# A change to a kernel

A Trainium2 kernel in raw Bass. Each change is traced through the code before it is run; then its result is given, and at the end why.

## The inputs

From the reference program:

~~~python
kernel_name = 'mk_conv_preact_d2_conv_nchw384_34d6cf'
~~~

The reference program's inputs, by name, type and shape:

~~~text
x: float32 [8, 384, 64, 64]
L0_conv_Wq: float32 [384, 384]
L0_conv_bq: float32 [384]
L0_conv_Wk: float32 [384, 384]
L0_conv_bk: float32 [384]
L0_conv_Wv: float32 [384, 384]
L0_conv_bv: float32 [384]
L0_conv_Wfc: float32 [384, 384]
L0_conv_bfc: float32 [384]
L1_conv_fft_filter: float32 [384, 8, 5]
L1_conv_w_in: float32 [384, 384]
L1_conv_w_dw: float32 [384, 1, 3, 3]
L1_conv_w_out: float32 [384, 192]
~~~

## The kernel

This version passes the check below. Parts that the changes do not touch are left out, as marked.

~~~python
import math
import numpy as np
import concourse.bass as bass
from concourse import mybir
from contextlib import ExitStack
B, C, H, W = 8, 384, 64, 64
NTOK = H * W
P = 128
KB = C // P
CHUNK = 512
NCH = NTOK // CHUNK
ROWS = CHUNK // W
TPC = CHUNK // P
NT = NCH * TPC
HEADS, HD = 6, 64
HALF = C // 2
ROT = HALF // 2
GROUP = C // 32
# ... lines 19 to 31 stand in the diff
GBLOCKS = [(k, m) for m in range(KB) for k in range(KB) if abs(k - m) <= 1]
def rotary_tables():
    inv = (np.float32(1.0) / np.float32(THETA) ** (np.arange(0, HALF, 2, dtype=np.float32) / np.float32(HALF))).astype(np.float32)
    part = np.arange(P)
    rows = (np.arange(NT)[None, :] * (P // W) + part[:, None] // W).astype(np.float32)
# ... lines 37 to 46 left out
def patch_basis():
# ... lines 48 to 50 left out
    for u in range(n):
        for v in range(n // 2 + 1):
# ... lines 53 to 62 left out
            for f in (np.cos(ang), np.sin(ang)):
                norm = np.sqrt((f ** 2).sum())
# ... lines 65 to 94 left out
def build_program(nc, x, wqkv_t, bqk, bv, wfc_t, bfc, filt, w_in_t, w_dw, w_out_t,
                  cos_h, sin_h, cs_w, mats, gavg, rowpick, out, images=B):
# ... lines 97 to 99 left out
    x_v = x.rearrange("b (k p) (c n) -> b p k c n", p=P, n=CHUNK)
    out_v = out.rearrange("b (k p) (c n) -> b p k c n", p=P, n=CHUNK)
    x1_dram = nc.dram_tensor("x1_scratch", (images, C, NTOK), fp32, kind="Internal").ap()
    x1_v = x1_dram.rearrange("b (k p) (c n) -> b p k c n", p=P, n=CHUNK)
    ctx = ExitStack()
    with ctx:
        def sb(name, shape, dt=fp32):
            return ctx.enter_context(nc.sbuf_tensor(name, shape, dt))
        def sem(name):
            return ctx.enter_context(nc.semaphore(name))
        t_cosh = sb("t_cosh", [P, NT, ROT])
        t_sinh = sb("t_sinh", [P, NT, ROT])
        t_csw = sb("t_csw", [P, 2, ROT])
        t_mats = sb("t_mats", [P, 5, P])
        ident, headmask, phi, phi_t, sel = (t_mats[:, j, :] for j in range(5))
# ... lines 115 to 126 left out
        wdw = sb("wdw", [P, KB, TAPS])
        wout_hi = sb("wout_hi", [P, 2, C], fp32r)
        wout_lo = sb("wout_lo", [P, 2, C], fp32r)
        g_hi = sb("g_hi", [P, CHUNK], fp32r)
# ... lines 131 to 137 stand in the diff
        dev = sb("dev", [P, 2, KB])
        gmean = sb("gmean", [P, 2, KB])
        gvar = sb("gvar", [P, 2, KB])
        gstd = sb("gstd", [P, 2, KB])
# ... lines 142 to 148 left out
        q_all = big[:, 0:NT * C].rearrange("p (t c) -> p t c", c=C)
# ... lines 150 to 163 left out
        (kvfix, kdiag, kv_t), (qt_lo, ), (xa, ) = overlay(
            [("kvfix", [P, KB, P], fp32), ("kdiag", [P, KB, P], fp32), ("kv_t", [P, KB, P], fp32)],
            [("qt_lo", [P, 2, KB, CHUNK], fp32r)],
            [("xa", [P, 2, KB, CHUNK], fp32)])
# ... lines 168 to 175 left out
        bank = [ctx.enter_context(nc.psum_tensor(f"bank{j}", [P, 512], fp32)) for j in range(8)]
        KVB = 6
        ABANK = ((0, 1, 2), (3, 4, 7))
        DFTB, INVB, OUTB = 2, 3, 4
        ACCB = (6, 7, 5)
# ... lines 181 to 189 left out
        s_xa = [sem(f"s_xa{j}") for j in range(2)]
# ... lines 191 to 217 left out
        s_res = sem("s_res")
# ... lines 219 to 226 left out
        s_img = sem("s_img")
        s_brd = sem("s_brd")
        s_tap = sem("s_tap")
        s_padd = sem("s_padd")
        s_ptap = sem("s_ptap")
        s_dw = sem("s_dw")
        s_gel = sem("s_gel")
        s_gate = sem("s_gate")
        s_rnd = sem("s_rnd")
        s_rest = sem("s_rest")
        s_past = sem("s_past")
        AHEAD = {s_lo: 6, s_xfree: 2, s_rope: 2, s_v: 2, s_kv: 2, s_tp: 6, s_ql: 2, s_qnp: 1, s_res: 6, s_t: 2,
                 s_dft: 2, s_f: 2, s_inv: 2, s_img: 2, s_x1s: 2, s_out: 6, s_elu: 2, s_qn: 1,
                 s_gate: 2, s_gel: 2, s_rest: 2, s_st[0]: 16, s_st[1]: 16}
# ... lines 241 to 243 left out
        def within(edge, a, b, off=0):
            return edge is None or a <= edge + off < b
        def chunk_of(view, i, c):
            return view[ds(i, 1), :, :, ds(c, 1), :].rearrange("b p k c n -> (b p) k (c n)")
        SPLIT = [(0, HALF, HD ** -0.5), (HALF, 2 * HALF, 1.0), (2 * HALF, 3 * HALF, HD ** -0.5),
                 (3 * HALF, 4 * HALF, 1.0), (4 * HALF, 6 * HALF, 1.0)]
        TG = 2
        NCST = 7
        def slot_of(q):
# ... lines 253 to 263 stand in the diff
            def first_load(c):
                sp.dma_start(first_x[:, c], x_v[0, :, :, c, :]).then_inc(s_first[c], 16)
            sp.dma_start(w_raw[:, :, :], wqkv_t.rearrange("(k p) n -> p k n", p=P)).then_inc(s_raw, 16)
            for c in range(3):
                first_load(c)
            sp.wait_ge(s_split, 1)
            sp.dma_start(w_raw[:, 0, C:3 * C], bqk[0:1, :].to_broadcast([P, 2 * C])).then_inc(s_raw, 16)
            sp.dma_start(w_raw[:, :, 0:C], w_in_t.rearrange("(k p) n -> p k n", p=P)).then_inc(s_raw, 16)
            for dst, src in ((t_mats, mats), (t_gavg, gavg), (t_rowpick, rowpick), (bfc_c, bfc), (wdw, w_dw),
                             (wout_raw, w_out_t)):
                sp.dma_start(dst[:], src).then_inc(s_cst, 16)
            sp.wait_ge(s_init, 1)
            sp.dma_start(fsel[0:filt.shape[0], :], filt).then_inc(s_cst, 16)
            for c in range(3, NCH):
                first_load(c)
            for c in range(2):
                sp.dma_start(xa[:, c], x_v[0, :, :, c, :]).then_inc(s_xa[c], 16)
            for dst, src in ((t_csw, cs_w), (t_cosh, cos_h), (t_sinh, sin_h)):
                sp.dma_start(dst[:], src).then_inc(s_tab, 16)
            sp.dma_start(bv_bc[:], bv[0:1, :].to_broadcast([P, C])).then_inc(s_late, 16)
            sp.dma_start(wfc[:], wfc_t.rearrange("(k p) n -> p k n", p=P)).then_inc(s_late, 16)
            def wait(sem, value):
                sp.wait_ge(sem, value)
                sp.sem_inc(s_past, 1)
            for i in range(images):
                def load_next(c, h, par):
                    wait(s_stat, i * 8 + c + (NCH - 1))
                    wait(s_st[par], (i * 8 + 1) * 16)
                    sp.dma_start(xr[:, par], chunk_of(x_v, (i + 1) & (images - 1), c)).then_inc(s_xr[par], 16)
                load_next(0, 0, 0)
                load_next(1, 0, 1)
                def load_a(c, h, edge, par):
                    wait(s_lo, (i * 16 + c) * 3 + 9)
                    sp.dma_start(xa[:, par], chunk_of(x_v, i, c + 2)).then_inc(s_xa[par], 16)
                    load_next(c + 2, h + 1, par)
                steps(NCH - 2, load_a)
                def part_b(c, h, edge, par):
                    if within(edge, 0, NCH, -2):
                        wait(s_res, (i * 16 + c) * 3 + 3)
                        sp.dma_start(chunk_of(x1_v, i, c - 2), xr[:, par]).then_inc(s_st[par], 16)
                    if within(edge, 0, NCH):
                        wait(s_x1s, i * 8 + c + 1)
                        wait(s_st[par], (i * 8 + h + 1) * 16)
                        if edge in (0, 1):
                            wait(s_stat, i * 8 + c + (2 * NCH - 1))
                        sp.dma_start(xr[:, par], chunk_of(x_v, i, c)).then_inc(s_xr[par], 16)
                steps(NCH + 2, part_b)
                wait(s_x1s, i * 8 + (NCH + 2))
                def load_c(c, h, par):
                    wait(s_lo, (i * 16 + c + NCH) * 3 + 3)
                    wait(s_st[par], (i * 8 + h + 2) * 16)
                    sp.dma_start(xa[:, par], chunk_of(x1_v, i, c)).then_inc(s_xa[par], 16)
                for u in range(2):
                    wait(s_out, (i * 16 + (NCH - 1 + u)) * 3 + 6)
                    load_c(u, 0, u)
# ... lines 319 to 327 stand in the diff
                        sp.dma_start(chunk_of(out_v, i, c - 2), xr[:, par]).then_inc(s_st[par], 16)
                    if within(edge, 0, NCH):
                        wait(s_st[par], (i * 8 + h + 5) * 16)
# ... lines 331 to 337 stand in the diff
            nc.gpsimd.memset(fsel[:], 0.0)
            nc.gpsimd.memset(ones_f[:], 1.0)
            nc.gpsimd.memset(vt[:, :, :, P:P + 1], 1.0)
# ... lines 341 to 343 left out
            def low_part(m, k, par, patches=False):
                gp.wait_ge(s_hi, m * 3 + (k + 1))
                dst, src, hi = x_lo[:, par, k], xa[:, par, k], x_hi[:, par, k].bitcast(fp32)
                if patches:
                    dst, hi = (ap.rearrange("p (w r s) -> p w r s", r=ROWS, s=16) for ap in (dst, hi))
                    src = by_patches(src)
                nc.gpsimd.tensor_tensor(dst, src, hi, ALU.subtract).then_inc(s_lo, 1)
# ... lines 351 to 357 left out
            for i in range(images):
                rotated_sum(i * NT, 0)
                def part_a(c, h, edge, par):
                    T = (i * 8 + c) * 4
                    for j in range(TPC):
                        if j < KB and within(edge, 0, NCH, 1):
                            low_part(i * 16 + c + 1, j, 1 - par)
                        if j < TPC - 1 or within(edge, 0, NCH, 1):
# ... lines 366 to 369 left out
                def times_ksum(c, par):
                    n = i * 8 + c
                    gp.wait_ge(s_tp, n * 3 + 3)
                    nc.gpsimd.tensor_tensor(qn[:, par], q_all[:, ds(c * 4, 4), :],
                                            kbc[:, :].unsqueeze(1).to_broadcast([P, TPC, C]), ALU.mult)\
                        .then_inc(s_prod, 1)
                gp.wait_ge(s_tp, i * NCH * 3 + 3)
                nc.gpsimd.tensor_tensor(qn[:, 0, 0:TG], q_all[:, 0:TG, :],
                                        kbc[:, :].unsqueeze(1).to_broadcast([P, TG, C]), ALU.mult).then_inc(s_prod, 1)
                def part_b(c, h, edge, par):
# ... lines 380 to 382 left out
                    nc.gpsimd.tensor_tensor(qn[:, par, 0:TG].rearrange("p t (h d) -> p (t h) d", d=HD),
                                            q_all[:, ds(c * 4, TG), :].rearrange("p t (h d) -> p (t h) d", d=HD),
                                            nrm[:, 0:TG * HEADS].unsqueeze(2).to_broadcast([P, TG * HEADS, HD]), ALU.mult)\
                        .then_inc(s_qnp, 1)
                    if within(edge, 0, NCH, 1):
# ... lines 388 to 397 left out
                def add_product(c, q):
                    n = i * 8 + c
                    gp.wait_ge(s_tap, n * POOL_TAPS + (q + 1))
                    if q > 1:
                        gp.wait_ge(s_padd, n * (POOL_TAPS - 1) + (q - 1))
                    nc.gpsimd.tensor_tensor(prod[:, 0], prod[:, 0], prod[:, slot_of(q)], ALU.add).then_inc(s_padd, 1)
                def part_c(c, h, edge, par):
# ... lines 405 to 411 stand in the diff
        @block.scalar
        def _(act):
            act.wait_ge(s_init, 1)
            def normalise(loads, par):
                act.wait_ge(s_xa[par], loads * 16)
                for k in range(KB):
                    nc.scalar.activation(xa[:, par, k], xa[:, par, k], ACT.Identity, bias=shift[:, 1, k:k + 1],
                                         scale=rstd[:, 1, k:k + 1]).then_inc(s_nrm, 1)
            def high_part(m, par, patches=False):
                act.wait_ge(s_xfree, m + 1)
                for k in range(KB):
                    act.wait_ge(s_nrm, m * 3 + (k + 1))
                    dst, src = x_hi[:, par, k], xa[:, par, k]
                    if patches:
                        dst, src = dst.rearrange("p (w r s) -> p w r s", r=ROWS, s=16), by_patches(src)
                    nc.scalar.activation(dst, src, ACT.Copy).then_inc(s_hi, 1)
# ... lines 428 to 441 left out
            for i in range(images):
                tile_a(i * NT, 0)
                def part_a(c, h, edge, par):
                    T = (i * 8 + c) * 4
                    for j in range(TPC):
                        if j == 0 and within(edge, 0, NCH, 1):
                            high_part(i * 16 + c + 1, 1 - par)
                        if j < TPC - 1 or within(edge, 0, NCH, 1):
# ... lines 450 to 471 left out
                def copy_img(T, c, j):
                    act.wait_ge(s_inv, T + 3)
                    dst = filt_img[:, :, ds(c * ROWS + 1, ROWS), 1 + 16 * j:17 + 16 * j]
                    src = bank[INVB][:, 0:C].rearrange("p (k r s) -> p k r s", k=KB, s=16)
                    nc.scalar.activation(dst, src, ACT.Copy).then_inc(s_img, 1)
                def gelu(c, last):
                    n = i * 8 + c
                    act.wait_ge(s_gate, n * 2 + 2)
                    act.wait_ge(s_dw, dw_count(i, c, (8, 2), last))
                    nc.scalar.activation(gel[HD:P, 1], bank[ACCB[2]][0:HD, :], ACT.Gelu).then_inc(s_gel, 1)
                    act.wait_ge(s_dw, dw_count(i, c, (8, 0), last))
                    nc.scalar.activation(gel[:, 0], bank[ACCB[0]][:, :], ACT.Gelu).then_inc(s_gel, 1)
                def round_gated(c):
# ... lines 485 to 488 left out
                    nc.scalar.activation(g_half[0:HD, :], bank[ACCB[2]][HD:P, :], ACT.Copy).then_inc(s_rnd, 1)
                    act.wait_ge(s_gate, n * 2 + 4)
                    nc.scalar.activation(g_hi[:, :], bank[ACCB[1]][:, :], ACT.Copy).then_inc(s_rnd, 1)
                def product(c, q, first=False):
                    n = i * 8 + c
                    if q == 0:
                        act.wait_ge(s_img, n * 4 + 6)
                        if not first:
                            act.wait_ge(s_dw, dw_count(i, c - 1, (6, 2)))
                    if q != slot_of(q):
                        act.wait_ge(s_padd, n * (POOL_TAPS - 1) + slot_of(q))
                    nc.scalar.activation(prod[:, slot_of(q)].rearrange("p (r s) -> p r s", s=W),
                                         filt_img[:, 2, ds(c * ROWS + q // 3, ROWS), q % 3:q % 3 + W], ACT.Copy,
                                         scale=wdw[:, 2, q:q + 1]).then_inc(s_tap, 1)
# ... lines 503 to 507 left out
                def part_c(c, h, edge, par):
                    T = (i * 8 + c) * 4
                    tile, conv, gated = (within(edge, 0, NCH, -d) for d in range(3))
# ... lines 511 to 515 left out
                    if gated:
# ... lines 517 to 525 left out
                    if gated:
# ... lines 527 to 531 left out
                    if tile:
                        copy_t(T + 3, 1)
                        if within(edge, 0, NCH, 1) and edge != 0:
                            normalise(i * 8 + 5 + h + par, 1 - par)
# ... lines 536 to 542 stand in the diff
                steps(NCH + 2, part_c)
        @block.vector
        def _(dve):
            dve.wait_ge(s_init, 1)
# ... lines 547 to 555 left out
            def split(hi, lo, raw, scale):
                link(nc.vector.tensor_scalar(hi, raw, scale, None, ALU.mult))
                return nc.vector.scalar_tensor_tensor(lo, raw, scale, hi.bitcast(fp32), ALU.mult, ALU.subtract)
# ... lines 559 to 572 left out
            nc.vector.tensor_scalar(wout_lo[HD:P, 1], wout_hi[HD:P, 1].bitcast(fp32), 0.0, None, ALU.mult)
            for a, b, scale in SPLIT[:4]:
# ... lines 575 to 577 left out
                link(nc.vector.tensor_scalar(tmp, tmp, t_rowpick[:, 1:2], None, ALU.mult))
                ins = nc.vector.scalar_tensor_tensor(hi, hi.bitcast(fp32), t_rowpick[:, 0:1], tmp, ALU.mult, ALU.add)
# ... lines 580 to 582 left out
            def group_norm(f):
# ... lines 584 to 598 left out
                nxt(nc.vector.tensor_tensor(newt[:, :, :], dev[:, :, :], dev[:, :, :], ALU.mult), 3)
# ... lines 600 to 604 left out
                nxt(nc.vector.tensor_tensor(newt[:, :, :], rstd[:, :, :], rstd[:, :, :], ALU.mult), 7)
                nxt(nc.vector.tensor_tensor(newt[:, :, :], newt[:, :, :], gvar[:, :, :], ALU.mult), 8)
                nxt(nc.vector.tensor_scalar(newt[:, :, :], newt[:, :, :], -0.5, 1.5, ALU.mult, ALU.add), 9)
                nxt(nc.vector.tensor_tensor(rstd[:, :, :], rstd[:, :, :], newt[:, :, :], ALU.mult), 10)
                nxt(nc.vector.scalar_tensor_tensor(shift[:, :, :], gmean[:, :, :], -1.0, rstd[:, :, :], ALU.mult, ALU.mult), 11)
# ... lines 610 to 617 stand in the diff
                dve.wait_ge(s_xa[par], loads * 16)
                for k in range(KB):
                    nc.vector.tensor_scalar(xa[:, par, k], xa[:, par, k], gmean[:, s, k:k + 1],
                                            rstd[:, s, k:k + 1], ALU.subtract, ALU.mult).then_inc(s_nrm, 1)
            def rope(T, tile, p2):
                wide = [P, 2, ROT, 2]
                dve.wait_ge(s_elu, T + 1)
                tabs = [(t_cosh[:, ds(tile, 1), :].rearrange("p a f -> p (a f)"),
                         t_sinh[:, ds(tile, 1), :].rearrange("p a f -> p (a f)")),
                        (t_csw[:, 0, :], t_csw[:, 1, :])]
                for b in range(2):
                    dve.wait_ge(s_qkv, T * 3 + (b + 1))
                    src = bank[ABANK[p2][b]][:, 0:C].rearrange("p (s f r) -> p s f r", s=2, r=2)
                    for dst, tab in zip((t1, t2), tabs[b]):
                        ins = nc.vector.tensor_tensor(dst[:, p2, b].rearrange("p s (f r) -> p s f r", r=2), src,
                                                      tab.unsqueeze(1).unsqueeze(3).to_broadcast(wide), ALU.mult)
                ins.then_inc(s_rope, 1)
            def elu(T, tile, p2):
# ... lines 636 to 638 left out
                for s, dst in enumerate((qdst, kt[:, p2].rearrange("p (b f) -> p b f", b=2))):
                    ins = nc.vector.scalar_tensor_tensor(dst, t2[:, p2, :, s], 1.0, t1[:, p2, :, s], ALU.min, ALU.add)
# ... lines 641 to 644 left out
            rope(0, 0, 0)
            for i in range(images):
                def part_a(c, h, edge, par):
                    T = (i * 8 + c) * 4
                    if within(edge, 0, NCH, 1):
                        normalise(0, i * 8 + 1 + h + par, 1 - par)
                    for j in range(TPC):
# ... lines 652 to 657 left out
                        if j < TPC - 1 or within(edge, 0, NCH, 1):
                            rope(T + j + 1, c * 4 + (j + 1), (j + 1) % 2)
# ... lines 660 to 662 left out
                dve.wait_ge(s_kv, i * NT + (NT + 2))
# ... lines 664 to 666 left out
                for j in range(KB):
                    ins = nc.vector.tensor_scalar(kdiag[:, j], ident, ksum[:, j:j + 1], None, ALU.mult)
                ins.then_inc(s_kd, 1)
                dve.wait_ge(s_late, 32)
                for j in range(KB):
                    ins = nc.vector.scalar_tensor_tensor(kvfix[:, j], bv_bc[:, j * P:(j + 1) * P], ksum[:, j:j + 1],
                                                         kvp[:, j, 0:P], ALU.mult, ALU.add)
                ins.then_inc(s_kd, 1)
                dve.wait_ge(s_kd, i * 5 + 3)
                nc.vector.tensor_tensor(kvfix[:, :, :], kvfix[:, :, :], headmask.unsqueeze(1).to_broadcast([P, KB, P]),
                                        ALU.mult).then_inc(s_kd, 1)
                def divide_q(c, par):
# ... lines 679 to 689 left out
                    nc.vector.tensor_tensor(by_head[:, TG * HEADS:],
                                            q_all[:, ds(c * 4 + TG, TPC - TG), :].rearrange("p t (h d) -> p (t h) d", d=HD),
                                            nrm[:, TG * HEADS:].unsqueeze(2).to_broadcast([P, (TPC - TG) * HEADS, HD]),
                                            ALU.mult).then_inc(s_qn, 1)
                def low_q(c, par, blocks=range(KB)):
                    for j in blocks:
# ... lines 696 to 706 stand in the diff
                        else:
                            ins = nc.vector.tensor_tensor(xr[:, par, m], ps, xr[:, par, m], ALU.add)
                        ins.then_inc(s_res, 1)
                dve.wait_ge(s_ka, i * 5 + 1)
                dve.wait_ge(s_elu, i * NT + (NT + 2))
                nc.vector.tensor_tensor(qn[:, 0, TG:TPC], q_all[:, TG:TPC, :],
                                        kbc[:, :].unsqueeze(1).to_broadcast([P, TPC - TG, C]), ALU.mult).then_inc(s_kd, 1)
# ... lines 714 to 720 left out
                def part_b(c, h, edge, par):
                    if within(edge, 0, NCH, 1):
                        divide_q(c + 1, 1 - par)
                    if edge == NCH:
                        for m in range(KB):
                            residual(i * 16 + c - 1, i * 12 + 4 + h + par, 1 - par, True, blocks=(m,))
                            dve.wait_ge(s_res, (i * 16 + c) * 3 + (m + 4))
# ... lines 728 to 730 left out
                    if within(edge, 0, NCH, -1):
                        residual(i * 16 + c - 1, i * 12 + 4 + h + par, 1 - par, True)
                    if within(edge, 0, NCH, 1):
                        low_q(c + 1, 1 - par, (0, 1))
                    if within(edge, 0, NCH, -1):
                        dve.wait_ge(s_res, (i * 16 + c) * 3 + 6)
# ... lines 737 to 740 left out
                    if within(edge, 0, NCH, 1):
# ... lines 742 to 744 left out
                def times_filter(T, p2):
                    dve.wait_ge(s_dft, T + 3)
                    dve.wait_ge(s_inv, T + 1)
                    nc.vector.tensor_tensor(gb[:, p2], bank[DFTB][:, 0:C], fsel[:, :], ALU.mult).then_inc(s_f, 1)
                ORDER = [(dy, dx) for dy in (-1, 0, 1) for dx in (-1, 0, 1)]
                def tap(c, q, k, last=False):
                    n = i * 8 + c
                    dy, dx = ORDER[q]
# ... lines 753 to 763 stand in the diff
                    nc.vector.scalar_tensor_tensor(dst, src, wdw[:, k, q:q + 1], so_far, ALU.mult, ALU.add)\
                        .then_inc(s_dw, 1)
                def gate_narrow(c, last):
                    n = i * 8 + c
                    dve.wait_ge(s_dw, dw_count(i, c, (8, 2), last))
                    dve.wait_ge(s_gel, n * 2 + 3)
                    b = bank[ACCB[2]][HD:P, :]
# ... lines 771 to 777 stand in the diff
                def rest_narrow(c):
                    dve.wait_ge(s_rnd, (i * 8 + c) * 2 + 1)
                    nc.vector.tensor_tensor(g_half[HD:P, :], bank[ACCB[2]][HD:P, :], g_half[HD:P, :].bitcast(fp32),
                                            ALU.subtract).then_inc(s_rest, 1)
                def rest_wide(c):
                    dve.wait_ge(s_rnd, (i * 8 + c) * 2 + 2)
                    nc.vector.tensor_tensor(g_lo[:, :], bank[ACCB[1]][:, :], g_hi[:, :].bitcast(fp32), ALU.subtract)\
                        .then_inc(s_rest, 1)
                normalise(1, i * 8 + 5, 0)
                for k in range(KB):
                    dve.wait_ge(s_hi, (i * 16 + NCH) * 3 + (k + 1))
                    nc.vector.tensor_tensor(x_lo[:, 0, k].rearrange("p (w r s) -> p w r s", r=ROWS, s=16), by_patches(xa[:, 0, k]),
# ... lines 790 to 792 left out
                dve.wait_ge(s_brd, i + 1)
                def part_c(c, h, edge, par):
                    T = (i * 8 + c) * 4
# ... lines 796 to 825 stand in the diff
                    if tile:
                        times_filter(T + 1, 1)
                    if conv:
                        tap(c - 1, 3, 0)
                    if gated:
                        rest_narrow(c - 2)
                        rest_wide(c - 2)
                    if conv:
                        tap(c - 1, 4, 0)
                    if tile:
                        times_filter(T + 2, 0)
                    if conv:
# ... lines 838 to 857 stand in the diff
            pe.wait_ge(s_init, 1)
            pe.wait_ge(s_cst, NCST * 16)
            nc.tensor.matmul(bank[6][:, 0:C], sel, fsel[:, :], start=True, stop=True).then_inc(s_filter, 1)
            def keep_warm(n, free):
                for _ in range(n):
                    nc.tensor.matmul(bank[free][:, :], win_hi[:, 0, 0:P], w_hi[:, 0, 0:CHUNK], start=True, stop=True)
            def group_avg(f, n_warm=0, free=0):
                for step, (wait, src) in enumerate(((1, lambda k: mv[:, :, k, 0]), (4, lambda k: dev[:, :, k]))):
                    if step == 1:
                        keep_warm(n_warm, free)
                    pe.wait_ge(s_gs, f * 11 + wait)
                    for m in range(KB):
                        ks = [k for k, mm in GBLOCKS if mm == m]
                        for k in ks:
                            ins = nc.tensor.matmul(bank[7][:, 2 * m:2 * m + 2], t_gavg[:, GBLOCKS.index((k, m)), :], src(k),
# ... lines 873 to 876 left out
            def split_product(dst, hi, lo, whi, wlo, m=None, first=True):
                for k in range(KB):
                    if m is not None:
                        pe.wait_ge(s_hi, m * 3 + (k + 1))
                    nc.tensor.matmul(dst, hi(k), whi(k), start=first and k == 0, stop=False)
                    nc.tensor.matmul(dst, hi(k), wlo(k), start=False, stop=False)
                for k in range(KB):
                    if m is not None:
# ... lines 885 to 896 stand in the diff
                        nc.tensor.matmul(dst, ones_r[:, :], qkbias[:, cols], start=True, stop=False)
                    ins = split_product(dst, lambda k: x_hi[:, par, k, tok], lambda k: x_lo[:, par, k, tok],
                                        lambda k: w_hi[:, k, cols], lambda k: w_lo[:, k, cols],
                                        m if j == 0 and b == 0 else None, first=(b == 2))
                    ins.then_inc(s_qkv, 1)
            def add_kv(T, j, first=False, last=False, frees=False):
# ... lines 903 to 905 left out
                for k in range(KB):
                    ins = nc.tensor.matmul(bank[KVB][:, k * (P + 1):(k + 1) * (P + 1)], kt[:, p2, k * P:(k + 1) * P],
                                           vt[:, p2, k, :], start=(first and k == 0), stop=last, skip_group_check=True)
                    if frees and k == 0:
                        ins.then_inc(s_xfree, 1)
                ins.then_inc(s_kv, 1)
# ... lines 912 to 923 stand in the diff
                    if within(edge, 0, NCH, 1):
                        project(T + 4, m + 1, 1 - par, 0)
                    if edge == NCH - 1:
                        keep_warm(4, 5)
                    add_kv(T + 2, 2)
                    if within(edge, 0, NCH, 1):
                        project(T + 5, m + 1, 1 - par, 1)
                    if edge == NCH - 1:
                        keep_warm(6, 5)
                    add_kv(T + 3, 3, last=(edge == NCH - 1))
                steps(NCH, part_a)
                keep_warm(4, 5)
                pe.wait_ge(s_kd, i * 5 + 2)
                nc.tensor.matmul(bank[0][:, 0:C], ones_f[:, :], kdiag[:, :, :], start=True, stop=True).then_inc(s_kp, 1)
                keep_warm(2, 5)
                pe.wait_ge(s_kd, i * 5 + 4)
                for j in range(KB):
                    ins = nc.tensor.transpose(bank[1][:, j * P:(j + 1) * P], kvfix[:, j], ident)
# ... lines 942 to 946 left out
                def transpose_q(c, par, blocks=range(KB)):
# ... lines 948 to 950 left out
                    for j in blocks:
                        pe.wait_ge(s_ql, n * 3 + (j + 1))
                        for u in range(TPC):
                            ins = nc.tensor.transpose(bank[(par + j) % 2][:, u * P:(u + 1) * P],
                                                      qn[:, par, u, j * P:(j + 1) * P], ident)
                        ins.then_inc(s_tp, 1)
                keep_warm(10, 5)
# ... lines 958 to 961 left out
                def part_b(c, h, edge, par):
                    r = (i * 16 + c) * 3
                    for m in range(KB):
                        if m == KB - 1 and within(edge, 0, NCH, 1):
                            transpose_q(c + 1, 1 - par)
                        pe.wait_ge(s_res, r + (m + 1))
                        dst = bank[2 + 3 * par + m][:, :]
                        cols = slice(m * P, (m + 1) * P)
                        for j in range(KB):
                            if m == 0:
                                pe.wait_ge(s_qt, (i * 8 + c) * 3 + (j + 1))
                            nc.tensor.matmul(dst, mout_hi[:, j, cols], qt_hi[:, par, j], start=(j == 0), stop=False)
                            nc.tensor.matmul(dst, mout_lo[:, j, cols], qt_hi[:, par, j], start=False, stop=False)
                        for j in range(KB):
                            if m == 0:
                                pe.wait_ge(s_ql, (i * 8 + c) * 3 + (j + 3))
                            ins = nc.tensor.matmul(dst, mout_hi[:, j, cols], qt_lo[:, par, j], start=False, stop=(j == KB - 1))
                        ins.then_inc(s_out, 1)
                steps(NCH, part_b)
                keep_warm(14, 0)
                group_avg(i + 1, 6, 0)
                keep_warm(10, 0)
                pe.wait_ge(s_split, 3)
                pe.wait_ge(s_res, i * 48 + (3 * NCH + 6))
                def t_tile(T, m, par, j):
                    p2 = j % 2
                    pe.wait_ge(s_t, T + 1)
                    pix = slice(j * P, (j + 1) * P)
                    split_product(bank[p2][:, 0:C], lambda k: x_hi[:, par, k, pix], lambda k: x_lo[:, par, k, pix],
                                  lambda k: win_hi[:, k], lambda k: win_lo[:, k], m if j == 0 else None).then_inc(s_tm, 1)
                def dft_tile(T, j):
                    p2 = j % 2
                    pe.wait_ge(s_t, T + 3)
                    pe.wait_ge(s_f, T + 2)
                    nc.tensor.matmul(bank[DFTB][:, 0:C], phi, tb[:, p2], start=True, stop=True).then_inc(s_dft, 1)
                def inverse_tile(T, j, frees=False):
                    p2 = j % 2
                    pe.wait_ge(s_f, T + 3)
                    pe.wait_ge(s_img, T + 2)
                    for k in range(KB):
                        ins = nc.tensor.matmul(bank[INVB][:, k * P:(k + 1) * P], gb[:, p2, k * P:(k + 1) * P], phi_t,
                                               start=True, stop=True)
# ... lines 1004 to 1013 stand in the diff
                    nc.tensor.matmul(dst, wout_hi[:, 0, cols], g_lo[:, :], start=False, stop=False)
                    nc.tensor.matmul(dst, wout_hi[:, 1, cols], g_half[:, :], start=False, stop=False)
                    nc.tensor.matmul(dst, wout_lo[:, 1, cols], g_half[:, :], start=False, stop=True).then_inc(s_out, 1)
                def taps(c, k, n_taps=PE_TAPS):
                    n = i * 8 + c
                    pe.wait_ge(s_img, n * 4 + 6)
                    if k == 0:
                        pe.wait_ge(s_gel, n * 2 + 2)
# ... lines 1022 to 1028 stand in the diff
                def part_c(c, h, edge, par):
                    T = (i * 8 + c) * 4
                    m = i * 16 + c + NCH
                    tile, prod = within(edge, 0, NCH), within(edge, 0, NCH, -2)
                    conv = within(edge, 0, NCH - 1, -1)
                    last = edge == NCH + 1
                    if edge == NCH:
# ... lines 1036 to 1074 stand in the diff
    import concourse.bacc as bacc
    from concourse.bass_utils import run_bass_kernel_spmd
    a = np.asarray
    images = x.shape[0]
# ... lines 1079 to 1084 left out
    arrays = {
        "x": a(x).reshape(images, C, NTOK),
# ... lines 1087 to 1100 left out
    out = nc.dram_tensor("out", (images, C, NTOK), mybir.dt.float32, kind="ExternalOutput").ap()
    build_program(nc, **aps, out=out, images=images)
    r = run_bass_kernel_spmd(nc, [arrays], core_ids=[0])
    return r.results[0]["out"].reshape(images, C, H, W)
~~~

## The check

Each version is built for the chip and then run in the instruction-level simulator with its race detector on. The run must end, and the outputs must be finite and agree with the reference within bounds. A version can fail by a data race, a semaphore race, a deadlock, NaN or inf, wrong values, a read of memory that it has not written, or a refusal by the build. The simulator fills memory that was never written with NaN and refuses most reads of bytes that still belong to an earlier tile.

## Change 1, to the kernel above

~~~diff
--- before.py
+++ after.py
@@ -19,13 +19,15 @@
 PATCH = 8
 HP, WP = H + 2, W + 2
 TAPS = 9
-PE_TAPS, PE_BLOCKS, PE_LAST = 2, 2, 6
+PE_TAPS, PE_BLOCKS = 2, 2
+PE_LAST = (6, 9)
 POOL_TAPS = 6
 EARLY = [(2, 0), (3, 0), (4, 0), (2, 1), (5, 0), (3, 1), (4, 1), (5, 1)]
 LATE = [(6, 2), (6, 0), (7, 2), (7, 0), (8, 2), (8, 0), (6, 1), (7, 1), (8, 1)]
 NE = len(EARLY)
 ND = NE + len(LATE)
-ND_IMAGE = NCH * ND - NE
+LAST = [(6, 2), (6, 0), (7, 2), (7, 0), (8, 2), (8, 0)]
+ND_IMAGE = (NCH - 1) * ND + len(LAST)
 GN_EPS = 1e-5
 NORM_EPS = 1e-6
 THETA = 10000.0
@@ -131,7 +133,7 @@
         g_lo = sb("g_lo", [P, CHUNK], fp32r)
         g_half = sb("g_half", [P, CHUNK], fp32r)
         fsel = sb("fsel", [P, C])
-        tapdiag = sb("tapdiag", [P, PE_BLOCKS, PE_LAST, P])
+        tapdiag = sb("tapdiag", [P, sum(PE_LAST), P])
         bn_x = sb("bn_x", [P, KB, NCH, 6])
         bn_x1 = sb("bn_x1", [P, KB, NCH, 6])
         mv = sb("mv", [P, 2, KB, 2])
@@ -253,11 +255,12 @@
             return q if q < 4 else q - 3
         def by_patches(ap):
             return ap.rearrange("p (r w s) -> p w r s", r=ROWS, s=16)
-        def out_bank(m, last=False):
-            return (ACCB[2], ACCB[0])[m % 2] if last else OUTB
+        def out_bank(c, m):
+            if c == NCH - 1:
+                return (ACCB[2], ACCB[0])[m % 2]
+            return INVB if c == NCH - 2 and m == 1 else OUTB
         def dw_count(i, c, step, last=False):
-            s = (EARLY + LATE).index(step)
-            return i * ND_IMAGE + c * ND + (s + 1 - (NE if last else 0))
+            return i * ND_IMAGE + c * ND + ((LAST if last else EARLY + LATE).index(step) + 1)
         block = ctx.enter_context(nc.Block())
         @block.sync
         def _(sp):
@@ -319,9 +322,9 @@
                 def part_c(c, h, edge, par):
                     if within(edge, 0, NCH, 2):
                         load_c(c + 2, h + 1, par)
-                    if edge in (NCH - 2, NCH - 1):
+                    if edge in (NCH - 2, NCH - 1) and i + 1 < images:
                         wait(s_lo, (i * 16 + c + (NCH + 2)) * 3 + 3)
-                        sp.dma_start(xa[:, par], chunk_of(x_v, (i + 1) & (images - 1), c - (NCH - 2)))\
+                        sp.dma_start(xa[:, par], chunk_of(x_v, i + 1, c - (NCH - 2)))\
                             .then_inc(s_xa[par], 16)
                     if within(edge, 0, NCH, -2):
                         wait(s_res, (i * 16 + c + NCH) * 3 + 3)
@@ -331,7 +334,7 @@
                         sp.dma_start(xr[:, par], chunk_of(x1_v, i, c)).then_inc(s_xr[par], 16)
                 steps(NCH + 2, part_c)
             for par in range(2):
-                wait(s_xa[par], (images * 8 + 1) * 16)
+                wait(s_xa[par], images * 8 * 16)
                 wait(s_st[par], (images * 8 + 1) * 16)
         @block.gpsimd
         def _(gp):
@@ -405,7 +408,7 @@
                     if within(edge, 0, NCH, -1):
                         for q in range(1, POOL_TAPS):
                             add_product(c - 1, q)
-                    if within(edge, 0, NCH):
+                    if within(edge, 0, NCH if i + 1 < images else NCH - 1):
                         for k in range(KB):
                             low_part(i * 16 + c + (NCH + 1), k, 1 - par, patches=(edge != NCH - 1))
                 steps(NCH + 1, part_c)
@@ -536,7 +539,7 @@
                         copy_img(T + 1, c, 1)
                         if within(edge, 0, NCH, 1) and edge != 0:
                             high_part(i * 16 + c + (NCH + 1), 1 - par, patches=True)
-                        if edge == NCH - 1:
+                        if edge == NCH - 1 and i + 1 < images:
                             high_part(i * 16 + 16, 0)
                         copy_img(T + 2, c, 2)
                         copy_img(T + 3, c, 3)
@@ -610,8 +613,8 @@
             group_norm(0)
             def convolution_constants():
                 for k in range(PE_BLOCKS):
-                    for q in range(PE_LAST):
-                        nc.vector.tensor_scalar(tapdiag[:, k, q], ident, wdw[:, k, q:q + 1], None, ALU.mult)
+                    for q in range(PE_LAST[k]):
+                        nc.vector.tensor_scalar(tapdiag[:, sum(PE_LAST[:k]) + q], ident, wdw[:, k, q:q + 1], None, ALU.mult)
                 dve.wait_ge(s_filter, 1)
                 nc.vector.tensor_copy(fsel[:], bank[6][:, 0:C]).then_inc(s_split, 1)
             def normalise(s, loads, par):
@@ -696,11 +699,11 @@
                         dve.wait_ge(s_qt, (i * 8 + c) * 3 + (j + 1))
                         nc.vector.tensor_tensor(qt_lo[:, par, j], bank[(par + j) % 2][:, :], qt_hi[:, par, j].bitcast(fp32),
                                                 ALU.subtract).then_inc(s_ql, 1)
-                def residual(r, loads, par, bias, last=False, blocks=(0, 1, 2)):
+                def residual(r, loads, par, bias, blocks=(0, 1, 2)):
                     dve.wait_ge(s_xr[par], loads * 16)
                     for m in blocks:
                         dve.wait_ge(s_out, r * 3 + (m + 7))
-                        ps = bank[2 + 3 * par + m if bias else out_bank(m, last)][:, :]
+                        ps = bank[2 + 3 * par + m if bias else out_bank(r - i * 16 - NCH, m)][:, :]
                         if bias:
                             ins = nc.vector.scalar_tensor_tensor(xr[:, par, m], ps, bfc_c[:, m:m + 1], xr[:, par, m],
                                                                  ALU.add, ALU.add)
@@ -753,11 +756,12 @@
                     src = filt_img[:, k, ds(c * ROWS + (1 + dy), ROWS), 1 + dx:1 + dx + W]
                     dst = bank[ACCB[k]][:, :].rearrange("p (r s) -> p r s", s=W)
                     so_far = dst
-                    if q == (PE_TAPS, PE_TAPS, POOL_TAPS)[k] or (last and q == PE_LAST):
+                    if q == (PE_TAPS, PE_TAPS, POOL_TAPS)[k] or (last and q == 6):
                         if k < PE_BLOCKS:
                             dve.wait_ge(s_ptap, n * PE_BLOCKS + (k + 1))
                         else:
                             dve.wait_ge(s_padd, (n + 1) * (POOL_TAPS - 1))
+                            dve.wait_ge(s_rest, n * 2 + 1)
                             so_far = prod[:, 0].rearrange("p (r s) -> p r s", s=W)
                     else:
                         dve.wait_ge(s_dw, dw_count(i, c, (q - 1, k), last))
@@ -771,7 +775,10 @@
                     nc.vector.tensor_tensor(b, gel[HD:P, 1], b, ALU.mult).then_inc(s_gate, 1)
                 def gate_wide(c, last):
                     n = i * 8 + c
-                    dve.wait_ge(s_dw, dw_count(i, c, (8, 1), last))
+                    if last:
+                        dve.wait_ge(s_ptap, (n + 1) * PE_BLOCKS)
+                    else:
+                        dve.wait_ge(s_dw, dw_count(i, c, (8, 1)))
                     dve.wait_ge(s_gel, n * 2 + 4)
                     b = bank[ACCB[1]][:, :]
                     nc.vector.tensor_tensor(b, gel[:, 0], b, ALU.mult).then_inc(s_gate, 1)
@@ -796,30 +803,43 @@
                     tile, gated = within(edge, 0, NCH), within(edge, 0, NCH, -2)
                     conv = within(edge, 0, NCH - 1, -1)
                     last = edge == NCH + 1
-                    def add_out(d, m, final=False):
+                    def add_out(d, m):
                         residual(i * 16 + c + (NCH - d), i * 12 + (8 if d == 2 else 7) + h + (0 if d == 2 else par),
-                                 (par + d) % 2, False, final, (m,))
+                                 (par + d) % 2, False, (m,))
+                    if last:
+                        for q, k in LAST:
+                            tap(c - 2, q, k, last)
+                        for m in range(KB):
+                            add_out(3, m)
+                        gate_narrow(c - 2, last)
+                        if i + 1 < images:
+                            rope((i + 1) * NT, 0, 0)
+                        rest_narrow(c - 2)
+                        gate_wide(c - 2, last)
+                        rest_wide(c - 2)
+                        for m in range(KB):
+                            add_out(2, m)
+                        return
                     if gated:
-                        if not last:
-                            dve.wait_ge(s_img, T + 2)
-                        tap(c - 2, 6, 2, last)
-                        tap(c - 2, 6, 0, last)
-                        tap(c - 2, 7, 2, last)
-                    if within(edge, 0, NCH, -3):
+                        dve.wait_ge(s_img, T + 2)
+                        tap(c - 2, 6, 2)
+                        tap(c - 2, 6, 0)
+                        tap(c - 2, 7, 2)
+                    if 3 <= c <= NCH:
                         add_out(3, 2)
                     if gated:
-                        tap(c - 2, 7, 0, last)
-                        tap(c - 2, 8, 2, last)
-                        tap(c - 2, 8, 0, last)
-                        tap(c - 2, 6, 1, last)
+                        tap(c - 2, 7, 0)
+                        tap(c - 2, 8, 2)
+                        tap(c - 2, 8, 0)
+                        tap(c - 2, 6, 1)
                     if tile:
                         times_filter(T, 0)
                     if gated:
-                        tap(c - 2, 7, 1, last)
+                        tap(c - 2, 7, 1)
                         gate_narrow(c - 2, last)
-                        tap(c - 2, 8, 1, last)
+                        tap(c - 2, 8, 1)
                         gate_wide(c - 2, last)
-                    if edge == NCH - 1:
+                    if edge == NCH - 1 and i + 1 < images:
                         normalise(0, i * 8 + 9, 0)
                     if conv:
                         tap(c - 1, 2, 0)
@@ -838,20 +858,16 @@
                         tap(c - 1, 2, 1)
                         tap(c - 1, 5, 0)
                         tap(c - 1, 3, 1)
-                    if last:
-                        rope((i + 1) * NT, 0, 0)
-                    if gated:
-                        add_out(2, 0, last)
+                    if 2 <= c < NCH:
+                        add_out(2, 0)
                     if tile:
                         times_filter(T + 3, 1)
                     if conv:
                         tap(c - 1, 4, 1)
-                    if gated:
-                        add_out(2, 1, last)
+                    if 2 <= c < NCH:
+                        add_out(2, 1)
                     if conv:
                         tap(c - 1, 5, 1)
-                    if last:
-                        add_out(2, 2, last)
                 steps(NCH + 2, part_c)
         @block.tensor
         def _(pe):
@@ -885,12 +901,12 @@
                         pe.wait_ge(s_lo, m * 3 + (k + 7))
                     ins = nc.tensor.matmul(dst, lo(k), whi(k), start=False, stop=(k == KB - 1))
                 return ins
-            def project(T, m, par, j):
+            def project(T, m, par, j, blocks=range(3)):
                 p2 = j % 2
                 pe.wait_ge(s_rope, T + 1)
                 pe.wait_ge(s_v, T + 1)
                 tok = slice(j * P, (j + 1) * P)
-                for b in range(3):
+                for b in blocks:
                     dst = bank[ABANK[p2][b]][:, 0:C]
                     cols = slice(b * C, (b + 1) * C)
                     if b < 2:
@@ -912,12 +928,13 @@
             for j in range(2):
                 project(j, 0, 0, j)
             for i in range(images):
-                pe.wait_ge(s_res, i * 48 + 6)
                 def part_a(c, h, edge, par):
                     T = (i * 8 + c) * 4
                     first = edge == 0
                     m = i * 16 + c
                     project(T + 2, m, par, 2)
+                    if first:
+                        pe.wait_ge(s_res, i * 48 + 6)
                     add_kv(T, 0, first=first)
                     project(T + 3, m, par, 3)
                     add_kv(T + 1, 1, frees=True)
@@ -1004,10 +1021,10 @@
                         if frees and k == 0:
                             ins.then_inc(s_xfree, 1)
                     ins.then_inc(s_inv, 1)
-                def out_block(c, m, last=False):
+                def out_block(c, m):
                     pe.wait_ge(s_rest, (i * 8 + c) * 2 + 4)
-                    pe.wait_ge(s_res, (i * 16 + c + NCH) * 3 + (m + (5 if last else 6)))
-                    dst = bank[out_bank(m, last)][:, :]
+                    pe.wait_ge(s_res, (i * 16 + c + NCH) * 3 + (m + 6 if c < NCH - 2 else 5 + max(m, 1)))
+                    dst = bank[out_bank(c, m)][:, :]
                     cols = slice(m * P, (m + 1) * P)
                     nc.tensor.matmul(dst, wout_hi[:, 0, cols], g_hi[:, :], start=True, stop=False)
                     nc.tensor.matmul(dst, wout_lo[:, 0, cols], g_hi[:, :], start=False, stop=False)
@@ -1022,7 +1039,7 @@
                     else:
                         pe.wait_ge(s_rest, n * 2 + 2)
                     for q in range(n_taps):
-                        ins = nc.tensor.matmul(bank[ACCB[k]][:, :], tapdiag[:, k, q],
+                        ins = nc.tensor.matmul(bank[ACCB[k]][:, :], tapdiag[:, sum(PE_LAST[:k]) + q],
                                                filt_img[:, k, ds(c * ROWS + q // 3, ROWS), q % 3:q % 3 + W],
                                                start=(q == 0), stop=(q == n_taps - 1))
                     ins.then_inc(s_ptap, 1)
@@ -1036,39 +1053,44 @@
                         pe.wait_ge(s_img, (i + 1) * NT + 2)
                         pe.wait_ge(s_f, (i + 1) * NT + 2)
                         pe.wait_ge(s_t, (i + 1) * NT + 2)
-                        project((i + 1) * NT, (i + 1) * 16, 0, 0)
-                        taps(c - 1, 0, PE_LAST)
-                        taps(c - 1, 1, PE_LAST)
-                    if tile:
-                        t_tile(T, m, par, 0)
-                        t_tile(T + 1, m, par, 1)
-                        dft_tile(T, 0)
-                        t_tile(T + 2, m, par, 2)
+                        if i + 1 < images:
+                            project((i + 1) * NT, (i + 1) * 16, 0, 0)
+                        taps(c - 1, 0, PE_LAST[0])
+                        for b in range(KB):
+                            out_block(c - 2, b)
+                        taps(c - 1, 1, PE_LAST[1])
+                    if last:
+                        pe.wait_ge(s_res, (i * 16 + c + NCH - 2) * 3 + 6)
+                        if i + 1 < images:
+                            project((i + 1) * NT + 1, (i + 1) * 16, 0, 1, (0, 1))
+                        for b in range(KB):
+                            out_block(c - 2, b)
+                        if i + 1 < images:
+                            project((i + 1) * NT + 1, (i + 1) * 16, 0, 1, (2,))
+                    if not tile:
+                        return
+                    t_tile(T, m, par, 0)
+                    t_tile(T + 1, m, par, 1)
+                    dft_tile(T, 0)
+                    t_tile(T + 2, m, par, 2)
                     if conv:
                         taps(c - 1, 0)
-                    if tile:
-                        dft_tile(T + 1, 1)
-                        inverse_tile(T, 0)
-                        t_tile(T + 3, m, par, 3)
-                        dft_tile(T + 2, 2)
-                        inverse_tile(T + 1, 1, frees=True)
+                    dft_tile(T + 1, 1)
+                    inverse_tile(T, 0)
+                    t_tile(T + 3, m, par, 3)
+                    dft_tile(T + 2, 2)
+                    inverse_tile(T + 1, 1, frees=True)
                     if conv:
                         taps(c - 1, 1)
-                    if last:
-                        keep_warm(30, 3)
                     if prod:
-                        out_block(c - 2, 0, last)
-                    if tile:
-                        dft_tile(T + 3, 3)
-                        inverse_tile(T + 2, 2)
+                        out_block(c - 2, 0)
+                    dft_tile(T + 3, 3)
+                    inverse_tile(T + 2, 2)
                     if prod:
-                        out_block(c - 2, 1, last)
-                    if tile:
-                        inverse_tile(T + 3, 3)
+                        out_block(c - 2, 1)
+                    inverse_tile(T + 3, 3)
                     if prod:
-                        out_block(c - 2, 2, last)
-                    if last:
-                        project((i + 1) * NT + 1, (i + 1) * 16, 0, 1)
+                        out_block(c - 2, 2)
                 steps(NCH + 2, part_c)
 def kernel(x, L0_conv_Wq, L0_conv_bq, L0_conv_Wk, L0_conv_bk, L0_conv_Wv, L0_conv_bv, L0_conv_Wfc, L0_conv_bfc,
            L1_conv_fft_filter, L1_conv_w_in, L1_conv_w_dw, L1_conv_w_out):
~~~

### Trace

1. Hunks in order.
- Constants: PE_LAST becomes (6, 9), LAST has six steps, ND_IMAGE = 7*17+6 = 125.
- tapdiag becomes [P, 15, P].
- `out_bank(c, m)` picks a bank by chunk, and `dw_count` indexes LAST.
- SP: the xa prefetch is skipped in the final image, and the final s_xa wait is images*8*16.
- Pool low_part and ACT high_part for the next image are skipped in the final image.
- DVE: tapdiag indices; residual banks; tap waits (s_ptap, new s_rest); gate_wide waits s_ptap; part_c gets a separate last branch.
- PE: project takes blocks; the s_res wait moves behind the first project; out_block waits; taps index; part_c tail at edges 8 and 9.

2. Does `3 <= c <= NCH` meet a plain integer? The `steps` body is left out. It fits in three lines (241 to 243), and `edge == NCH` and `c // ...` style use are consistent with an unrolled Python loop. Printed lines show nothing that contradicts c = edge. It is taken as an integer.

3. s_dw counts. Chunks 0 to 6 give 17 each = 119, and the last chunk gives 6, total 125 = ND_IMAGE. tap(7,8,0,last) is index 5, so its count is i*125+125. ACT's gelu(7) waits for (8,2) → 124 and (8,0) → 125, both in LAST. tap(7,7,2) waits for (6,2), and (8,0) waits for (7,0), both present. Nothing in printed code asks LAST for (8,1), since gate_wide branches. Counts agree.

4. Who computes k=1 of chunk 7? PE runs `taps(c - 1, 1, PE_LAST[1])` with nine taps: rows start 56 + q//3, at most 58, so rows 58..65 of HP=66. tapdiag slots 6..14 are all written by `range(PE_LAST[k])`. Row 65 is border. PE does not wait on s_brd itself, but DVE waits `s_brd, i + 1` before any times_filter, and PE waits s_f. Ordered. s_img n*4+6 = 34 for n=7 covers all of chunk 7.

5. k=0 of chunk 7: six PE taps (q 0..5), then DVE 6, 7, 8. `last and q == 6` waits s_ptap >= 7*2+1 = 15, which is taps(7,0). For k=2, q=6 equals POOL_TAPS, with s_padd 40 and s_rest 15: initial 2 + 12 for chunks 0..5 + narrow(6) = 15. Satisfied at edge 8, so no stall.

6. Banks of out_block. s_res starts at 6.
- c<6 waits R+m+6 with the single bank 4, as before.
- c=6: banks 4, 3, 4, waits R+6, R+6, R+7. m=1 goes to bank 3 (INVB). Its readers are copy_img, and `pe.wait_ge(s_img, (i + 1) * NT + 2)` at edge 8 has all of them done. m=2 reuses bank 4 after residual (6,0).
- c=7: banks 5, 6, 5, waits R+6, R+6, R+7. The s_rest wait 18 puts gating, gelu and rounding of banks 5 and 6 before it.
No same-bank overlap of PE with a reader here.

7. Is there a cycle across edges 8 and 9? PE edge 8: taps(7,0) needs gelu(6). out_block(6,0) needs s_rest 16 (rest of chunk 6, DVE edge 8) and s_res 48 (residual (5,2), DVE edge 8, whose s_out comes from PE edge 7). out_block(6,2) needs s_res 49, residual (6,0), which DVE does in its last branch after LAST taps. Those taps need s_ptap 15, issued earlier on PE, and Pool's edge-8 products. PE then does taps(7,1) → 16. DVE: residual(6,*), gate_narrow, rope, rest_narrow, then gate_wide waits s_ptap 16. ACT's round narrow precedes its `s_gate, n * 2 + 4` wait, so rest_narrow before gate_wide can proceed. The hidden waits at lines 485 to 488 cannot be checked; a wait for chunk 6's output blocks would be met already. No cycle.

8. PE edge 9: `(i * 16 + c + NCH - 2) * 3 + 6` with c=9 is (i*16+15)*3+6, all residuals of chunk 6. Then blocks 0, 1 write banks 3, 4. Block 2 writes bank 7 after out_block(7) has waited for rest_wide(7), the last reader of 7. s_qkv goes up in order 0, 1, 2. s_rope wait (i+1)*NT+2 equals the count after this image's ropes, so it does not wait for the moved rope.

9. Residual arguments. Edge 8, d=3: chunk 5, loads i*12+7+4 = 11, par 1: the eleventh load. Edge 9, d=3: chunk 6, loads 7+4+1 = 12, par 0. Edge 9, d=2: chunk 7, 8+4 = 12, par 1. Steady add_out(2,0/1) at c=2..7 and add_out(3,2) at c=3..8 cover chunks 0..5. All 24 residuals are made once, in order. SP's store of chunk 6 at edge 8 waits R+9 and holds nothing DVE or PE needs for the residuals of chunk 6: the next image's xa loads of chunks 0 and 1 are issued at edges 6 and 7.

10. Moved s_res wait: project(T+2) before it writes banks 0, 1, 2. The outstanding residuals read 5 and 6. add_kv (bank 6) and keep_warm (bank 5) come after it. s_rope and s_v guard 0, 1, 2. Closed.

11. Final image: s_xa per parity is 1 initial + 3 load_a + 4 load_c = 8 per image, so images*8*16 is reached. Removed prefetch, normalise, high_part, low_part, project and rope go away together. Pool's limit NCH-1 still gives low_part up to chunk 7.

12. rope now stands before rest_narrow and gate_wide, and is unordered with PE taps(7,1). It writes t1, t2 and reads banks 0, 1. Do t1, t2 share bytes with gel or filt_img? The overlay lines 150 to 163 and 168 to 175 are left out. Banks: rope reads 0, 1 while PE writes 7, 5, 6, 3, 4. Nothing printed shows a conflict, but an overlay with gel would break this.

13. tapdiag grows by 3*128*4 = 1536 bytes per partition; the total cannot be formed. The operands of the tapdiag write stay [P, P] in SBUF, legal for VectorE. The Trainium skill's PSUM page warns that two engines in one bank and quadrant collide; steps 6, 8 and 10 kept them apart.

14. Weighing: counts, banks and waits balance. The riskiest new access is out_block(6,1) in bank 3, closed by the s_img wait at edge 8 and by PE's edge-9 s_res wait before projecting into it. The remaining doubt is the moved rope against hidden overlays. The forecast is a pass.

Verdict before the run: it passes the check (chance of passing: 77 in 100).

### Result

The version passed the check. It also gave the right result on a Trainium2 chip.

## Why change 1 passed

A near version failed with a data race:

~~~text
RaceCondition: Single-core race (core 0)
WRITE(bank5) without proper synchronization with prior op READ(bank5) which is DVE instruction #672, but this WRITE is only synchronized with DVE instructions through #671.
Prior Instruction I-11834 : DVE TensorTensor wait:S[s_rnd]>=13 out=[dt.float32r@g_half_set+32768:[[512, 64], [1, 512]]] in=[dt.float32@bank5_set+32768:[[512, 64], [1, 512]], dt.float32@g_half_set+32768:[[512, 64], [1, 512]]] op=AluOpType.subtract  update:S[s_rest]++1
[cut]
~~~

From that version to this one:

~~~diff
--- before.py
+++ after.py
@@ -762,4 +762,5 @@
                         else:
                             dve.wait_ge(s_padd, (n + 1) * (POOL_TAPS - 1))
+                            dve.wait_ge(s_rest, n * 2 + 1)
                             so_far = prod[:, 0].rearrange("p (r s) -> p r s", s=W)
                     else:
~~~

The easiest place to break is bank 5, `ACCB[2]`, between the last two chunks. `rest_narrow` reads `bank[ACCB[2]][HD:P, :]`. By the printed order the next writer is `tap(7, 6, 2, last)`, first in `LAST`, which overwrites the bank from `prod`. The message gives the reader's `S[s_rnd]>=13`; `(i * 8 + c) * 2 + 1` is 13 for chunk 6 of image 0. It does not print the writer.

In the kernel before the change `add_out(2, 0, last)` stood between them. Its s_out wait followed an `out_block` that had waited `s_rest` to `(i * 8 + c) * 2 + 4`, so it covered the read. Steady edges still have this through `if 2 <= c < NCH`. At edge 8 that condition is false, `conv` is false too, and `add_out(3, 2)` comes before `rest_narrow`. The tap's s_padd wait does not cover the read.

The added `dve.wait_ge(s_rest, n * 2 + 1)` is 15 for chunk 7: 2 at the start, 12 from chunks 0 to 5, 1 from `rest_narrow(6)`. It orders exactly that read before the write. The rule, that queue order on DVE is not enough, comes from the message. The Trainium skill's VectorE page shows the same-engine danger only for read-after-write. The near version on a chip: not run.

The trace in hindsight. Only half by the right cause. Step 5 recounts the new s_rest wait correctly as 15, but asks only whether it stalls. It never asks which read it protects, and step 14 names `out_block(6,1)` as the riskiest access instead.

Step 2 is false once. "`c // ...` style use": the printed lines have `q // 3`, no `c //`. "Printed lines show nothing that contradicts c = edge" stands: `return edge is None or a <= edge + off < b` allows an edge of None, but does not contradict it. Its integer c was a guess about the left-out `steps`; the pass shows that the comparisons on c work.

Steps 7 and 12 also rested on left-out lines, and the pass leaves no fault there that the check sees. Step 13's open space total is settled: it was built.

To carry over. When a change removes or moves a block between a DVE read of a PSUM bank and the next DVE write of it, find which wait in that block ordered the pair, and check the last trip, where conditions drop other waits, for a replacement.
